# Re-basing the SBUF layout of the working region and giving the transposed attention probabilities a new home

A Trainium2 kernel in raw Bass, reviewed for correctness before it was run.

## The reference

~~~python
import numpy as np
import jax
import jax.numpy as jnp
def _softmax(x, axis=-1):
    return jax.nn.softmax(x, axis=axis)
def _gelu(x):
    return jax.nn.gelu(x, approximate=True)
def _silu(x):
    return jax.nn.silu(x)
def _sigmoid(x):
    return jax.nn.sigmoid(x)
def _layernorm(x, axis=-1, eps=1e-05):
    m = jnp.mean(x, axis=axis, keepdims=True)
    v = jnp.var(x, axis=axis, keepdims=True)
    return (x - m) / jnp.sqrt(v + eps)
def _scatter_add(tgt, idx, src, axis=0):
    return tgt.at[idx].add(src)
def _segment_sum(src, seg, n):
    return jax.ops.segment_sum(src, seg, n)
kernel_name = 'mk_perceiver_d1_seqx_r2_feef65'
def setup_inputs(seed: int=0):
    np.random.seed(seed)
    _w = jnp.asarray
    def _rec_inputs():
        import jax
        import jax.numpy as jnp
        _rk = jax.random.key(seed)
        x = -0.0003929 + 0.9999 * jax.random.normal(jax.random.fold_in(_rk, 1), (1, 256, 512), jnp.float32)
        _lenS = 256 - jax.random.randint(jax.random.fold_in(_rk, 7), (1,), 0, max(1, 256 // 4) + 1, jnp.int32)
        _lenS2 = 25088 - jax.random.randint(jax.random.fold_in(_rk, 8), (1,), 0, max(1, 25088 // 4) + 1, jnp.int32)
        _ctx_1024P = jax.random.normal(jax.random.fold_in(_rk, 11), (1, 16, 512), jnp.float32)
        _ctx_1024c = jax.random.dirichlet(jax.random.fold_in(_rk, 511), 0.3 * jnp.ones((16,), jnp.float32), (1, 25088))
        _ctx_1024t = jnp.einsum('bsk,bkd->bsd', _ctx_1024c, _ctx_1024P)
        _ctx_1024t = _ctx_1024t * jax.lax.rsqrt(jnp.mean(jnp.square(_ctx_1024t)) + 1e-12) * 0.953939
        ctx_1024 = 4.13588e-05 + 0.999923 * (_ctx_1024t + 0.3 * jax.random.normal(jax.random.fold_in(_rk, 611), (1, 25088, 512), jnp.float32))
        return (x, ctx_1024)
    x, ctx_1024 = _rec_inputs()
    def _L0_xattn_setup():
        import jax, jax.numpy as jnp
        import numpy as np
        H = 512
        B = 8
        L_CHAR = 1024
        L_SUB = 512
        def _linear(x, W, b):
            return jnp.einsum('blh,oh->blo', x, W) + b
        def _interp_linear(x, out_len):
            L_in = x.shape[1]
            pos = (jnp.arange(out_len, dtype=x.dtype) + 0.5) * (L_in / out_len) - 0.5
            pos = jnp.clip(pos, 0.0, L_in - 1)
            lo = jnp.floor(pos).astype(jnp.int32)
            hi = jnp.minimum(lo + 1, L_in - 1)
            w = (pos - lo.astype(x.dtype))[None, :, None]
            return x[:, lo] * (1 - w) + x[:, hi] * w
        key = jax.random.key(seed)
        ks = jax.random.split(key, 18)
        s = 0.02
        inp = {'char_emb': jax.random.normal(ks[0], (B, L_CHAR, H), jnp.float32), 'subword_emb': jax.random.normal(ks[1], (B, L_SUB, H), jnp.float32)}
        names = ['Wq_c', 'Wk_s', 'Wv_s', 'Wq_s', 'Wk_c', 'Wv_c']
        for i, n in enumerate(names):
            inp[n] = jax.random.normal(ks[2 + 2 * i], (H, H), jnp.float32) * s
            inp['b' + n[1:]] = jax.random.normal(ks[3 + 2 * i], (H,), jnp.float32) * s
        inp['Wg'] = jax.random.normal(ks[14], (H, 2 * H), jnp.float32) * s
        inp['bg'] = jax.random.normal(ks[15], (H,), jnp.float32) * s
        return inp
    _L0_xattn_all = _L0_xattn_setup()
    _L0_xattn_in = {k: v for k, v in _L0_xattn_all.items() if k in ('Wq_c', 'bq_c', 'Wk_s', 'bk_s', 'Wv_s', 'bv_s', 'Wq_s', 'bq_s', 'Wk_c', 'bk_c', 'Wv_c', 'bv_c', 'Wg', 'bg')}
    del _L0_xattn_all
    def _L0_attn_setup():
        import jax, jax.numpy as jnp
        import numpy as np
        D_MODEL, D_K, D_V, N_HEADS = (512, 64, 64, 16)
        BATCH, N_CTX = (2, 1024)
        def half_causal_allowed(n):
            i = jnp.arange(n)[:, None]
            j = jnp.arange(n)[None, :]
            top = (i < n // 2) & (j < n // 2)
            bot = (i >= n // 2) & (j <= i)
            return top | bot
        key = jax.random.key(seed)
        ks = jax.random.split(key, 8)
        s_in = 1.0 / np.sqrt(D_MODEL)
        s_out = 1.0 / np.sqrt(D_V * N_HEADS)
        return {'x': jax.random.normal(ks[0], (BATCH, N_CTX, D_MODEL), jnp.float32), 'Wq': jax.random.uniform(ks[1], (D_MODEL, D_K * N_HEADS), jnp.float32, -s_in, s_in), 'bq': jax.random.uniform(ks[2], (D_K * N_HEADS,), jnp.float32, -s_in, s_in), 'Wk': jax.random.uniform(ks[3], (D_MODEL, D_K * N_HEADS), jnp.float32, -s_in, s_in), 'bk': jax.random.uniform(ks[4], (D_K * N_HEADS,), jnp.float32, -s_in, s_in), 'Wv': jax.random.uniform(ks[5], (D_MODEL, D_V * N_HEADS), jnp.float32, -s_in, s_in), 'bv': jax.random.uniform(ks[6], (D_V * N_HEADS,), jnp.float32, -s_in, s_in), 'Wo': jax.random.uniform(ks[7], (D_V * N_HEADS, D_MODEL), jnp.float32, -s_out, s_out)}
    _L0_attn_all = _L0_attn_setup()
    _L0_attn_in = {k: v for k, v in _L0_attn_all.items() if k in ('Wq', 'bq', 'Wk', 'bk', 'Wv', 'bv', 'Wo')}
    del _L0_attn_all
    def _L0_ffn_setup():
        import jax, jax.numpy as jnp
        import numpy as np
        H = 512
        I = 1024
        E = 32
        B, S = (4, 1024)
        def _grouped_mm(a, w, group_sizes):
            return jax.lax.ragged_dot(a, w, group_sizes)
        def _swiglu(x, gw, uw, dw):
            return jax.nn.silu(x @ gw) * (x @ uw) @ dw
        key = jax.random.key(seed)
        ks = jax.random.split(key, 8)
        scale = 0.02
        inp = {'hidden_states': jax.random.normal(ks[0], (B, S, H), dtype=jnp.float32), 'gate_w': jax.random.normal(ks[1], (H, E), dtype=jnp.float32) * scale, 'shared_gate_w': jax.random.normal(ks[2], (H, I), dtype=jnp.float32) * scale, 'shared_up_w': jax.random.normal(ks[3], (H, I), dtype=jnp.float32) * scale, 'shared_down_w': jax.random.normal(ks[4], (I, H), dtype=jnp.float32) * scale, 'routed_gate_w': jax.random.normal(ks[5], (E, H, I), dtype=jnp.float32) * scale, 'routed_up_w': jax.random.normal(ks[6], (E, H, I), dtype=jnp.float32) * scale, 'routed_down_w': jax.random.normal(ks[7], (E, I, H), dtype=jnp.float32) * scale}
        return inp
    _L0_ffn_all = _L0_ffn_setup()
    _L0_ffn_in = {k: v for k, v in _L0_ffn_all.items() if k in ('gate_w', 'shared_gate_w', 'shared_up_w', 'shared_down_w', 'routed_gate_w', 'routed_up_w', 'routed_down_w')}
    del _L0_ffn_all
    return {'x': x, 'ctx_1024': ctx_1024, 'L0_xattn_Wq_c': _L0_xattn_in['Wq_c'], 'L0_xattn_bq_c': _L0_xattn_in['bq_c'], 'L0_xattn_Wk_s': _L0_xattn_in['Wk_s'], 'L0_xattn_bk_s': _L0_xattn_in['bk_s'], 'L0_xattn_Wv_s': _L0_xattn_in['Wv_s'], 'L0_xattn_bv_s': _L0_xattn_in['bv_s'], 'L0_xattn_Wq_s': _L0_xattn_in['Wq_s'], 'L0_xattn_bq_s': _L0_xattn_in['bq_s'], 'L0_xattn_Wk_c': _L0_xattn_in['Wk_c'], 'L0_xattn_bk_c': _L0_xattn_in['bk_c'], 'L0_xattn_Wv_c': _L0_xattn_in['Wv_c'], 'L0_xattn_bv_c': _L0_xattn_in['bv_c'], 'L0_xattn_Wg': _L0_xattn_in['Wg'], 'L0_xattn_bg': _L0_xattn_in['bg'], 'L0_attn_Wq': _L0_attn_in['Wq'], 'L0_attn_bq': _L0_attn_in['bq'], 'L0_attn_Wk': _L0_attn_in['Wk'], 'L0_attn_bk': _L0_attn_in['bk'], 'L0_attn_Wv': _L0_attn_in['Wv'], 'L0_attn_bv': _L0_attn_in['bv'], 'L0_attn_Wo': _L0_attn_in['Wo'], 'L0_ffn_gate_w': _L0_ffn_in['gate_w'], 'L0_ffn_shared_gate_w': _L0_ffn_in['shared_gate_w'], 'L0_ffn_shared_up_w': _L0_ffn_in['shared_up_w'], 'L0_ffn_shared_down_w': _L0_ffn_in['shared_down_w'], 'L0_ffn_routed_gate_w': _L0_ffn_in['routed_gate_w'], 'L0_ffn_routed_up_w': _L0_ffn_in['routed_up_w'], 'L0_ffn_routed_down_w': _L0_ffn_in['routed_down_w']}
def reference(x, ctx_1024, L0_xattn_Wq_c, L0_xattn_bq_c, L0_xattn_Wk_s, L0_xattn_bk_s, L0_xattn_Wv_s, L0_xattn_bv_s, L0_xattn_Wq_s, L0_xattn_bq_s, L0_xattn_Wk_c, L0_xattn_bk_c, L0_xattn_Wv_c, L0_xattn_bv_c, L0_xattn_Wg, L0_xattn_bg, L0_attn_Wq, L0_attn_bq, L0_attn_Wk, L0_attn_bk, L0_attn_Wv, L0_attn_bv, L0_attn_Wo, L0_ffn_gate_w, L0_ffn_shared_gate_w, L0_ffn_shared_up_w, L0_ffn_shared_down_w, L0_ffn_routed_gate_w, L0_ffn_routed_up_w, L0_ffn_routed_down_w):
    import jax
    import jax.numpy as jnp
    def _L0_xattn_ref(char_emb, subword_emb, Wq_c, bq_c, Wk_s, bk_s, Wv_s, bv_s, Wq_s, bq_s, Wk_c, bk_c, Wv_c, bv_c, Wg, bg):
        import jax, jax.numpy as jnp
        import numpy as np
        H = 512
        B = 8
        L_CHAR = 1024
        L_SUB = 512
        def _linear(x, W, b):
            return jnp.einsum('blh,oh->blo', x, W) + b
        def _interp_linear(x, out_len):
            L_in = x.shape[1]
            pos = (jnp.arange(out_len, dtype=x.dtype) + 0.5) * (L_in / out_len) - 0.5
            pos = jnp.clip(pos, 0.0, L_in - 1)
            lo = jnp.floor(pos).astype(jnp.int32)
            hi = jnp.minimum(lo + 1, L_in - 1)
            w = (pos - lo.astype(x.dtype))[None, :, None]
            return x[:, lo] * (1 - w) + x[:, hi] * w
        h = char_emb.shape[-1]
        scale = 1.0 / jnp.sqrt(jnp.asarray(h, char_emb.dtype))
        Q_char = _linear(char_emb, Wq_c, bq_c)
        K_sub = _linear(subword_emb, Wk_s, bk_s)
        V_sub = _linear(subword_emb, Wv_s, bv_s)
        scores = jnp.einsum('bqh,bkh->bqk', Q_char, K_sub) * scale
        char2sub = jnp.einsum('bqk,bkh->bqh', jax.nn.softmax(scores, axis=-1), V_sub)
        Q_sub = _linear(subword_emb, Wq_s, bq_s)
        K_char = _linear(char_emb, Wk_c, bk_c)
        V_char = _linear(char_emb, Wv_c, bv_c)
        scores2 = jnp.einsum('bqh,bkh->bqk', Q_sub, K_char) * scale
        sub2char = jnp.einsum('bqk,bkh->bqh', jax.nn.softmax(scores2, axis=-1), V_char)
        L_char = char_emb.shape[1]
        if sub2char.shape[1] != L_char:
            sub2char = _interp_linear(sub2char, L_char)
        gate_in = jnp.concatenate([char2sub, sub2char], axis=-1)
        gate = jax.nn.sigmoid(jnp.einsum('blh,oh->blo', gate_in, Wg) + bg)
        return gate * char2sub + (1 - gate) * sub2char
    def _L0_attn_ref(x, Wq, bq, Wk, bk, Wv, bv, Wo):
        import jax, jax.numpy as jnp
        import numpy as np
        D_MODEL, D_K, D_V, N_HEADS = (512, 64, 64, 16)
        BATCH, N_CTX = (2, 1024)
        def half_causal_allowed(n):
            i = jnp.arange(n)[:, None]
            j = jnp.arange(n)[None, :]
            top = (i < n // 2) & (j < n // 2)
            bot = (i >= n // 2) & (j <= i)
            return top | bot
        b, n, _ = x.shape
        h, dk, dv = (N_HEADS, D_K, D_V)
        q = (x @ Wq + bq).reshape(b, n, h, dk).transpose(0, 2, 1, 3)
        k = (x @ Wk + bk).reshape(b, n, h, dk).transpose(0, 2, 1, 3)
        v = (x @ Wv + bv).reshape(b, n, h, dv).transpose(0, 2, 1, 3)
        scores = jnp.einsum('bhqd,bhkd->bhqk', q / jnp.sqrt(jnp.float32(dk)), k)
        allowed = half_causal_allowed(n)
        scores = jnp.where(allowed, scores, -jnp.inf)
        attn = jax.nn.softmax(scores, axis=-1)
        out = jnp.einsum('bhqk,bhkd->bhqd', attn, v)
        out = out.transpose(0, 2, 1, 3).reshape(b, n, h * dv)
        return out @ Wo
    def _L0_ffn_ref(hidden_states, gate_w, shared_gate_w, shared_up_w, shared_down_w, routed_gate_w, routed_up_w, routed_down_w):
        import jax, jax.numpy as jnp
        import numpy as np
        H = 512
        I = 1024
        E = 32
        B, S = (4, 1024)
        def _grouped_mm(a, w, group_sizes):
            return jax.lax.ragged_dot(a, w, group_sizes)
        def _swiglu(x, gw, uw, dw):
            return jax.nn.silu(x @ gw) * (x @ uw) @ dw
        b, s, h = hidden_states.shape
        x = hidden_states.reshape(-1, h)
        shared_out = _swiglu(x, shared_gate_w, shared_up_w, shared_down_w)
        logits = x @ gate_w
        topk_ids = jnp.argmax(logits, axis=-1)
        topk_val = jnp.max(logits, axis=-1)
        scores = jax.nn.sigmoid(topk_val)[:, None]
        xs = x * scores
        tokens_per_expert = jnp.zeros((E,), jnp.int32).at[topk_ids].add(1)
        order = jnp.argsort(topk_ids)
        sorted_x = xs[order]
        g = _grouped_mm(sorted_x, routed_gate_w, tokens_per_expert)
        u = _grouped_mm(sorted_x, routed_up_w, tokens_per_expert)
        d = _grouped_mm(jax.nn.silu(g) * u, routed_down_w, tokens_per_expert)
        inv = jnp.argsort(order)
        routed_out = d[inv]
        return (shared_out + routed_out).reshape(b, s, h)
    x = x + _L0_xattn_ref(_layernorm(x, axis=-1), ctx_1024, L0_xattn_Wq_c, L0_xattn_bq_c, L0_xattn_Wk_s, L0_xattn_bk_s, L0_xattn_Wv_s, L0_xattn_bv_s, L0_xattn_Wq_s, L0_xattn_bq_s, L0_xattn_Wk_c, L0_xattn_bk_c, L0_xattn_Wv_c, L0_xattn_bv_c, L0_xattn_Wg, L0_xattn_bg)
    x = x + _L0_attn_ref(_layernorm(x, axis=-1), L0_attn_Wq, L0_attn_bq, L0_attn_Wk, L0_attn_bk, L0_attn_Wv, L0_attn_bv, L0_attn_Wo)
    x = x + _L0_ffn_ref(_layernorm(x, axis=-1), L0_ffn_gate_w, L0_ffn_shared_gate_w, L0_ffn_shared_up_w, L0_ffn_shared_down_w, L0_ffn_routed_gate_w, L0_ffn_routed_up_w, L0_ffn_routed_down_w)
    return x
_drawn_inputs = setup_inputs
def setup_inputs(seed=0):
    import zlib
    import numpy as np
    out = dict(_drawn_inputs(seed))
    spreads = {}
    factors = {'L0_xattn_Wq_c': 6.737,
     'L0_xattn_bq_c': 8.0,
     'L0_xattn_Wk_s': 6.923,
     'L0_xattn_bk_s': 8.0,
     'L0_xattn_bv_s': 4.925,
     'L0_xattn_Wq_s': 8.0,
     'L0_xattn_bq_s': 8.0,
     'L0_xattn_Wk_c': 8.0,
     'L0_xattn_bk_c': 8.0,
     'L0_xattn_Wv_c': 4.007,
     'L0_xattn_bv_c': 5.114,
     'L0_xattn_Wg': 8.0,
     'L0_xattn_bg': 8.0,
     'L0_attn_Wq': 5.31,
     'L0_attn_bq': 8.0,
     'L0_attn_Wk': 5.319,
     'L0_attn_bk': 8.0,
     'L0_attn_bv': 3.492}
    for name, (base, spread) in spreads.items():
        noise = np.random.default_rng([zlib.crc32(name.encode()), seed]).standard_normal(out[name].shape)
        drawn = base * np.exp(spread * noise) if base else spread * noise
        out[name] = jnp.asarray(drawn.astype(out[name].dtype))
    for name, factor in factors.items():
        out[name] = (out[name] * factor).astype(out[name].dtype)
    return out
~~~

## The kernel before

This version failed with a data race:

~~~text
RaceCondition: Single-core race (core 0)
WRITE(wide3_161) without proper synchronization with prior op WRITE(patt_t_81) which is Activation instruction #314, but this WRITE is only synchronized with Activation instructions through #313. The current op is SDMA packets on HWDGE queue of SP (qSPDynamicHW) engines 0,1,2,3,4,5,6,7,8,9,10,11,12,13,14,15 (#246 on engine 0).
Prior Instruction I-3197 : ACT Activation wait:S[apt_in_psum]>=3 out=[dt.float32@patt_t_81_set+768:[[1536, 128], [1, 384]]] in=[dt.float32@ps_set:[[4096, 128], [1, 384]], 0, 1, 0] func=ActivationFunctionType.Copy  update:S[apt_ready]++1
Current Instruction I-388 :  SP DMACopy wait:S[va_in_psum]>=4 out=[dt.float32@wide3_161_set:[[4096, 128], [1, 4096]]] in=[dt.float32@in_r_gate_set+524288:[[4096, 128], [1, 4096]]] queue=qSPDynamicHW mode=Copy oob_is_err=True cce_op=AluOpType.bypass single_packet=False ant_dge_precooked=True  update:S[tile_loaded3]+=16
~~~

Parts that the change does not touch are left out, as marked.

~~~python
import concourse.bass as bass
from concourse import mybir
from contextlib import ExitStack
F32 = mybir.dt.float32
F32R = mybir.dt.float32r
BF16 = mybir.dt.bfloat16
I32 = mybir.dt.int32
ACT = mybir.ActivationFunctionType
ALU = mybir.AluOpType
AX_X = mybir.AxisListType.X
P = 128
D = 512
NQ = 256
NK = 25088
HC = D // P
QT = NQ // P
BLK = 512
NB = NK // BLK
NS = NB // 2
Q = 32
G = P // Q
KT = BLK // P
NSEL = 2 * NQ
NH = 16
DK = 64
DA = NH * DK
AC = DA // P
HB = 4
SB = 3
E = 32
FI = 1024
IC = FI // P
SLOT = 32
OV = NQ // SLOT - 1
RING = 2
NR = 8
NSH = 12
JG = P // SLOT
GW = FI // JG
XSCALE = float(D) ** -0.5
ASCALE = float(DK) ** -0.5
EPS = 1e-5
LOWEST = -3.0e38
MASKED = -1.0e30
assert NB * BLK == NK and NB % 2 == 1 and NS % 2 == 0 and (E - NSH) % RING == 0 and NSEL == HC * P
class Chain:
    def __init__(self, eng, sem):
        self.eng, self.sem, self.n, self.i, self.per = eng, sem, 0, None, 0
    def __call__(self, ins):
        self.n += 1
        ins.then_inc(self.sem, 1)
        self.eng.wait_ge(self.sem, self.n if self.i is None else self.i * self.per + self.n)
    def enter(self, i, per):
        self.i, self.per, self.mark = i, per, self.n
    def leave(self, trips):
        assert self.n - self.mark == self.per, self.n - self.mark
        self.n, self.i = self.mark + self.per * trips, None
def perceiver_layer(nc, a):
    with ExitStack() as ctx:
        LOW = 16512
        RINGB = 81888
        WB = D * FI * 4 // P
        def at(name, shape, dt, offset):
            return nc.alloc_sbuf_tensor_at(name, shape, dt, offset=offset)
        cursor = [LOW]
        def place(name, shape, dt=F32):
            size = 4 if dt in (F32, F32R, I32) else 2
            for s in shape[1:]:
                size *= s
            t = at(name, shape, dt, cursor[0])
            cursor[0] += (size + 31) // 32 * 32
            assert cursor[0] <= RINGB, (name, cursor[0])
            return t
        ident = place("ident", [P, P])
        identb = place("identb", [P, P], BF16)
        maskb = place("maskb", [P, P], BF16)
        ones = place("ones", [P, P])
        upper = place("upper", [P, P])
        iota32i = place("iota32i", [P, SLOT], I32)
        iota32 = place("iota32", [P, SLOT])
        slot_tab_i = place("slot_tab_i", [P, E + OV], I32)
        slot_tab = place("slot_tab", [P, E + OV])
        x = place("x", [P, QT, D])
        cols = place("cols", [P, 32])
        st = place("st", [P, 116])
        w_router = place("w_router", [P, HC, E])
        small = cursor[0] = (cursor[0] + 4095) // 4096 * 4096
        LOOPB = RINGB // 4096 * 4096
        acc = place("acc", [P, QT, D])
        pt_hi = place("pt_hi", [P, 2, QT * KT, P], F32R)
        q_hi = place("q_hi", [P, HC, NQ], F32R)
        q_lo = place("q_lo", [P, HC, NQ], F32R)
        s2c = place("s2c", [P, QT, D])
        s2c_t = place("s2c_t", [P, HC, NQ])
        w_gate2 = place("w_gate2", [P, HC, D])
        acc_t = at("acc_t", [P, HC, NQ], F32, small + 4096)
        c2s = at("c2s", [P, QT, D], F32, small + 16384)
        c2s_t = at("c2s_t", [P, HC, NQ], F32, small + 36864)
        gate = at("gate", [P, QT, D], F32, small)
        an = at("an", [P, QT, D], F32, small + 8192)
        a_t = at("a_t", [P, HC, NQ], F32, small + 12288)
        q_t = at("q_t", [P, AC, NQ], F32, small)
        o_t = at("o_t", [P, AC, NQ], F32, small)
        k_t = at("k_t", [P, AC, NQ], F32, small + 24576)
        va = at("va", [P, QT, DA], F32, small + 32768)
        rows = at("rows", [P, 5 * D], F32, small + 40960)
        patt = at("patt", [P, HB, 384], F32, small + 40960)
        patt_t = at("patt_t", [P, HB, 384], F32, small + 16384)
        assert small + 40960 + 5 * D * 4 <= LOOPB
        cursor[0] = small
        y = place("y", [P, QT, D])
        y_t = place("y_t", [P, HC, NQ])
        low_at = cursor[0]
        cursor[0] = low_at + 2 * WB
        h_t = place("h_t", [P, 2, NQ])
        slot_row = place("slot_row", [P, NQ])
        xg = place("xg", [P, HC, SLOT])
        gsel = place("gsel", [P, QT, SLOT])
        sg = place("sg", [P, GW])
        hh = place("hh", [P, GW])
        hh_t = place("hh_t", [P, IC, SLOT])
        dd = place("dd", [P, D])
        scat_at = cursor[0]
        scat = place("scat", [P, NQ])
        slot_rep = at("slot_rep", [P, QT, P], F32, scat_at)
        cmp = place("cmp", [P, E, OV])
        eo_i = place("eo_i", [P, 8], I32)
        logits = place("logits", [P, QT, E])
        onehot = place("onehot", [P, QT, E])
        scaled_hot = place("scaled_hot", [P, QT, E])
        ahead = place("ahead", [P, QT, E])
        more_hot = place("more_hot", [P, QT, SLOT])
        iota_m = place("iota_m", [P, E])
        counts, extra, before, upto0, upto1 = (place(n, [P, E])[:, :] for n in
                                               ("counts", "extra", "before", "upto0", "upto1"))
        pre = [upto0, upto1]
        thr = place("thr", [P, OV])[:, :]
        eo = place("eo", [P, OV + 1])[:, :]
        tsel = place("tsel", [P, QT, OV])[:, :, :]
        tok = place("tok", [P, 10 * QT])
        maxlog, tscale, eidm, rank, passes, tile_no, rem, is_more, s_first, s_more = (
            tok[:, k * QT:(k + 1) * QT] for k in range(10))
        kb = HC * BLK * 4
        ctt = [at(f"ctt{k}", [P, HC, BLK], F32, LOOPB + k * kb) for k in range(2)]
        ctt_lo = [at(f"ctt_lo{k}", [P, HC, BLK], F32R, LOOPB + k * kb) for k in range(2)]
        ctt_hi = [at(f"ctt_hi{k}", [P, HC, BLK], F32R, LOOPB + (2 + k) * kb) for k in range(2)]
        nat = [at(f"nat{k}", [P, KT, D], F32, LOOPB + (4 + k) * kb) for k in range(2)]
        nat_lo = [at(f"nat_lo{k}", [P, KT, D], F32R, LOOPB + (4 + k) * kb) for k in range(2)]
        nat_hi = [at(f"nat_hi{k}", [P, KT, D], F32R, LOOPB + (6 + k) * kb) for k in range(2)]
        end_nat = at("end_nat", [P, KT, D], F32, LOOPB + kb)
        end_nat_lo = at("end_nat_lo", [P, KT, D], F32R, LOOPB + kb)
        end_nat_hi = at("end_nat_hi", [P, KT, D], F32R, LOOPB + 3 * kb)
        pexp = at("pexp", [P, 2, QT * KT, P], F32, LOOPB + 8 * kb)
        turned = at("turned", [P, G, 2, QT * KT, Q], F32, LOOPB + 9 * kb)
        end_pt_hi = at("end_pt_hi", [P, QT * KT, P], F32R, LOOPB + 9 * kb)
        end_pt_lo = at("end_pt_lo", [P, QT * KT, P], F32R, LOOPB + 9 * kb + 4096)
        pt = at("pt", [P, G, 2, QT * KT, Q], F32, LOOPB + 10 * kb)
        pt_lo = at("pt_lo", [P, 2, QT * KT, P], F32R, LOOPB + 11 * kb)
        xn = at("xn", [P, QT, D], F32, RINGB + 10 * kb)
        c_t = at("c_t", [P, HC, NQ], F32, small + 20480)
        bias2 = at("bias2", [P, NQ], F32, small + 24576)
        bqs_rep = at("bqs_rep", [P, HC, P], F32, small + 25600)
        o = RINGB + 11 * kb
        qc_t = at("qc_t", [P, HC, NQ], F32, o)
        kc_t = at("kc_t", [P, HC, NQ], F32, o + 4096)
        o = RINGB + 12 * kb
        sc2 = at("sc2", [P, 4, NQ], F32, o)
        pavg = at("pavg", [P, QT, NQ], F32, o + 4096)
        pavg_t = at("pavg_t", [P, QT, NQ], F32, o + 6144)
        o = RINGB + 13 * kb
        kq_t = at("kq_t", [P, HC, NQ], F32, o)
        vc = at("vc", [P, QT, D], F32, o + 4096)
        o = RINGB + 12 * kb
        w_qc, w_ks, w_kc, w_qs, w_vc, sel_t = (at(n, [P, HC, D], F32, o + k * kb) for k, n in
                                              enumerate(("w_qc", "w_ks", "w_kc", "w_qs", "w_vc", "sel_t")))
        w_vs = at("w_vs", [P, HC, D], F32, LOOPB + 2 * kb)
        w_gate1 = at("w_gate1", [P, HC, D], F32, LOOPB)
        w_q = at("w_q", [P, HC, DA], F32, RINGB + 2 * 3 * WB)
        w_k = at("w_k", [P, HC, DA], F32, RINGB + (2 * 3 + 1) * WB)
        w_v = at("w_v", [P, HC, DA], F32, RINGB + (2 * 3 + 2) * WB)
        w_o = at("w_o", [P, AC, D], F32, RINGB + 2 * 3 * WB)
        wg_shared = at("wg_shared", [P, HC, FI], F32, RINGB)
        wu_shared = at("wu_shared", [P, HC, FI], F32, RINGB + WB)
        wd_shared = at("wd_shared", [P, IC, D], F32, RINGB + 2 * WB)
        tile_at = [RINGB + 3 * WB, RINGB + 4 * WB, RINGB + 5 * WB, low_at, RINGB + 7 * WB, RINGB + 8 * WB, low_at + WB, RINGB + 6 * WB]
        wide = [at(f"wide{p}", [P, HC, FI], F32, tile_at[p]) for p in range(NR)]
        deep = [at(f"deep{p}", [P, IC, D], F32, tile_at[p]) for p in range(NR)]
        ring_homes = [(0, 1, 2), (7, 4, 5)]
        ps = ctx.enter_context(nc.psum_tensor("ps", [P, 8, 512], F32))
        def bank(k, n=1):
            return ps[:, k, :] if n == 1 else ps[:, k:k + n, :]
        b_qc, b_kc, b_ks, b_qs = cols[:, 0:4], cols[:, 4:8], cols[:, 8:12], cols[:, 12:16]
        b_q, b_k = cols[:, 16:24], cols[:, 24:32]
        r_vc, r_vs, r_g, r_v = rows[:, 0:D], rows[:, D:2 * D], rows[:, 2 * D:3 * D], rows[:, 3 * D:5 * D]
        names = """
        x_loaded0 x_loaded1 cols_loaded rows_loaded wqc_loaded wks_loaded wkc_loaded wqs_loaded wvc_loaded sel_loaded
        wg2_loaded wg1_loaded wvs_loaded nat_loaded0 nat_loaded1 ctt_loaded0 ctt_loaded1 end_nat_loaded strips_stored pt_loaded watt_loaded wo_loaded
        gsh_loaded ush_loaded dsh_loaded
        tile_loaded0 tile_loaded1 tile_loaded2 tile_loaded3 tile_loaded4 tile_loaded5 tile_loaded6 tile_loaded7
        wr_loaded out_stored
        identb_made ident_made consts_made pool_step dve_step act_step
        var_ready sd_ready
        xn_ready ct_in_psum ct_ready0 ct_ready1 qc_in_psum qc_ready kc_in_psum kc_ready qk_in_psum cb_in_psum
        cb_ready qhi_ready qlo_ready rep_ready bias2_in_psum bias2_ready kq_in_psum kq_ready vc_in_psum vc_ready
        sc2_in_psum sc2_taken neg2_ready p2_ready pavg_ready pavgt_in_psum pavgt_ready s2ct_in_psum s2ct_ready
        s2c_in_psum s2c_ready
        nat_hi_ready nat_lo_ready ctt_hi_ready ctt_lo_ready scores_ready bias_ready exp_ready alpha_ready
        turned_ready end_pt_in_psum pt_hi_ready pt_lo_ready products_done end_products acc_ready
        acct_in_psum acct_ready c2s_in_psum c2s_ready c2st_in_psum c2st_ready gate_in_psum z_ready
        gate_ready an_ready at_in_psum at_ready qa_in_psum qa_ready ka_in_psum ka_ready
        va_in_psum va_ready
        as_in_psum abias_ready aexp_ready aprob_ready apt_in_psum apt_ready aot_in_psum aot_ready ao_in_psum
        y_ready yt_in_psum yt_ready logits_in_psum maxlog_ready token_scale_ready onehot_ready ranks_in_psum counts_in_psum
        sh_gate_in_psum sh_up_in_psum sh_silu_ready sh_h_ready sh_down_done
        gsel_ready gather_in_psum slotrep_ready slotrow_in_psum slotrow_ready
        xg_ready gate_done silu_ready up_done h_ready ht_ready down_done d_ready scat_ready
        scatter_done overflow_known out_ready last_loaded0 last_loaded1 down_part d_part piece_done cleared
        """.split()
        s = {n: ctx.enter_context(nc.semaphore(n)) for n in names}
        x_loaded = [s["x_loaded0"], s["x_loaded1"]]
        nat_loaded = [s["nat_loaded0"], s["nat_loaded1"]]
        ctt_loaded = [s["ctt_loaded0"], s["ctt_loaded1"]]
        tile_loaded = [s["tile_loaded0"], s["tile_loaded1"], s["tile_loaded2"], s["tile_loaded3"],
                       s["tile_loaded4"], s["tile_loaded5"], s["tile_loaded6"], s["tile_loaded7"]]
        def cell(k, n=1):
            return st[:, k:k + n]
        stats, mv, rstd = cell(0, 12), cell(12, 4), cell(16, 2)
        cb, mrun, nbias, dmax = cell(18, 2), [cell(20, 2), cell(22, 2)], cell(24, 2), cell(28, 2)
        alpha, lrun = [cell(32, 2), cell(34, 2)], cell(40, 2)
        bmax, btop = cell(100, 4), cell(104, 2)
        rsum = [cell(108, 4), cell(112, 4)]
        lrec, max2, neg2, sum2, rec2 = cell(42, 2), cell(44, 4), cell(48, 4), cell(52, 4), cell(80, 4)
        amax, aneg, asum, arec = ([cell(k + 2 * m, 2) for m in range(HB)] for k in (60, 68, 84, 92))
        var, sd, newt, eps = cell(76, 2), cell(78, 2), cell(58, 2), cell(26, 1)
        strips = nc.dram_tensor("strips", (P, G, 2 * QT * KT * Q), F32, kind="Internal").ap()
        block = ctx.enter_context(nc.Block())
        head_bank = [6, 7, 2]
        def turn_place(e, k):
            return (3 * e + k) % NR
        def turn_count(e, k):
            return ((3 * e + k) // NR + 1) * 16
        def turns_at(p):
            return [i for i in range(3 * NSH) if i % NR == p]
        side = [slice(h * D // 2, (h + 1) * D // 2) for h in range(2)]
        def down_bank(h):
            return 3 - h
        def piece_bank(h, t):
            return 6 + t if h == 0 else t
        def tile_view(p, k):
            return deep[p] if k == 2 else wide[p]
        shared_parts = [("up", 0)]
        for i in range(1, IC):
            shared_parts += [("gate", i), ("up", i), ("down", i - 1)]
        shared_parts += [("down", IC - 1)]
        shared_work = [tuple(shared_parts[2 * n:2 * n + 2]) for n in range(NSH)]
        def chunks(w, n=P):
            return w.rearrange("(c p) n -> p c n", p=n)
        def runs(w):
            return w.rearrange("(p c) n -> p (c n)", c=HC)
        def flat(t):
            return t[:, :, :].rearrange("p c n -> p (c n)")
        def every_fourth(t, k, c):
            return t[:, k, c:D:HC]
        @block.sync
        def _(sp):
            for t in range(QT):
                sp.dma_start(x[:, t, :], a["x"].rearrange("a (t p) d -> p (a t) d", p=P)[:, t, :]).then_inc(x_loaded[t], 16)
            sp.dma_start(flat(w_qc), runs(a["w_qc_t"])).then_inc(s["wqc_loaded"], 16)
            sp.dma_start(cols[:, :], a["bias_cols"]).then_inc(s["cols_loaded"], 16)
            sp.dma_start(flat(w_kc), runs(a["w_kc_t"])).then_inc(s["wkc_loaded"], 16)
            sp.dma_start(w_ks[:, :, :], chunks(a["w_ks"])).then_inc(s["wks_loaded"], 16)
            sp.dma_start(w_qs[:, :, :], chunks(a["w_qs"])).then_inc(s["wqs_loaded"], 16)
            def load_columns(b, par):
                sp.dma_start(ctt[par][:, :, :], chunks(a["ctx_t"])[:, :, bass.ds(b * BLK, BLK)]).then_inc(ctt_loaded[par], 16)
            def load_rows(b, dst, sem):
                sp.dma_start(dst[:, :, :], a["ctx_rows"][bass.ds(b * BLK, BLK), :].rearrange("(t p) d -> p t d", p=P)
                             ).then_inc(sem, 16)
            def spread(u):
                sp.wait_ge(s["turned_ready"], u * 2 + 2)
                for g in range(G):
                    sp.dma_start(strips.rearrange("(k j) g n -> j k g n", k=G)[:, :, g, :],
                                 turned[g * Q:(g + 1) * Q, :, :, :, :].rearrange("j k h w i -> j k (h w i)")
                                 ).then_inc(s["strips_stored"], 16)
                sp.wait_ge(s["strips_stored"], u * (16 * G) + 16 * G)
                sp.dma_start(pt[:, :, :, :, :].rearrange("p g h w i -> p (g h w i)"), strips.rearrange("p g n -> p (g n)")
                             ).then_inc(s["pt_loaded"], 16)
            def pair(u, last=False):
                sp.wait_ge(s["scores_ready"], u * 2 + 1)
                load_columns(u * 2 + 2, 0)
                sp.wait_ge(s["scores_ready"], u * 2 + 2)
                if last:
                    load_rows(NB - 1, end_nat, s["end_nat_loaded"])
                else:
                    load_columns(u * 2 + 3, 1)
                sp.wait_ge(s["products_done"], u * 2 - 1)
                load_rows(u * 2, nat[0], nat_loaded[0])
                spread(u)
                sp.wait_ge(s["products_done"], u * 2)
                load_rows(u * 2 + 1, nat[1], nat_loaded[1])
            load_columns(0, 0)
            load_columns(1, 1)
            sp.dma_start(sel_t[:, :, :], chunks(a["sel_t"])).then_inc(s["sel_loaded"], 16)
            load_rows(0, nat[0], nat_loaded[0])
            load_rows(1, nat[1], nat_loaded[1])
            sp.dma_start(flat(w_vc), runs(a["w_vc_t"])).then_inc(s["wvc_loaded"], 16)
            sp.dma_start(rows[:, :], a["bias_rows"].partition_broadcast(P)).then_inc(s["rows_loaded"], 16)
            sp.dma_start(w_gate2[:, :, :], chunks(a["w_g_t"][D:2 * D, :])).then_inc(s["wg2_loaded"], 16)
            sp.dma_start(flat(w_router), runs(a["w_router"])).then_inc(s["wr_loaded"], 16)
            sp.wait_ge(s["scores_ready"], 1)
            load_columns(2, 0)
# ... lines 311 to 416 left out
        def _(pe):
# ... lines 418 to 581 left out
            def c2s_tile(t):
                pe.wait_ge(s["acct_ready"], t + 1)
                pe.wait_ge(s["wvs_loaded"], 16)
                for c in range(HC):
                    last = mm(ps[:, t, :], acc_t[:, c, t * P:(t + 1) * P], w_vs[:, c, :], start=(c == 0), stop=(c == HC - 1))
                last.then_inc(s["c2s_in_psum"], 1)
            def c2s_transposes(t):
# ... lines 589 to 592 left out
            def gate1_tile(t):
                pe.wait_ge(s["c2st_ready"], t + 1)
                pe.wait_ge(s["wg1_loaded"], 16)
                for c in range(HC):
                    last = mm(ps[:, 2 + t, :], c2s_t[:, c, t * P:(t + 1) * P], w_gate1[:, c, :],
                              start=False, stop=(t == 0 and c == HC - 1))
                return last
# ... lines 600 to 661 left out
            def head_transposes(h):
                pe.wait_ge(s["aprob_ready"], h + 1)
                for k in range(3):
                    last = pe.transpose(ps[:, h % 2, k * P:(k + 1) * P], patt[:, h % HB, k * P:(k + 1) * P], ident[:, :])
                last.then_inc(s["apt_in_psum"], 1)
            def pair_products(c):
# ... lines 668 to 671 left out
                for o, h in heads:
                    mm(o[:, 0:NQ], va[:, 0, h * DK:(h + 1) * DK], patt_t[:, h % HB, 0:NQ], start=True, stop=True)
                for o, h in heads:
                    last = mm(o[:, P:NQ], va[:, 1, h * DK:(h + 1) * DK], patt_t[:, h % HB, NQ:NQ + P], start=False, stop=True,
                              skip_group_check=True)
                last.then_inc(s["aot_in_psum"], 1)
# ... lines 678 to 866 left out
        def _(act):
# ... lines 868 to 950 left out
            def acc_columns(t):
                act.wait_ge(s["acct_in_psum"], t + 1)
                act.activation(acc_t[:, :, t * P:(t + 1) * P], ps[:, 6 + t, :].rearrange("p (c n) -> p c n", n=P), ACT.Copy
                               ).then_inc(s["acct_ready"], 1)
            def c2s_columns(t):
                act.wait_ge(s["c2st_in_psum"], t + 1)
                act.activation(c2s_t[:, :, t * P:(t + 1) * P], ps[:, 4 + t, :].rearrange("p (c n) -> p c n", n=P), ACT.Copy
                               ).then_inc(s["c2st_ready"], 1)
            def gate_tile(t):
# ... lines 960 to 979 left out
            def head_exps(h):
                act.wait_ge(s["abias_ready"], h + 1)
                o, m = ps[:, head_bank[h % SB], :], h % HB
                act.activation(patt[:, m, 0:P], o[:, 0:P], ACT.Exp, bias=aneg[m][:, 0:1], scale=ASCALE,
                               accum_out=asum[m][:, 0:1])
                act.activation(patt[:, m, P:3 * P], o[:, P:3 * P], ACT.Exp, bias=aneg[m][:, 1:2], scale=ASCALE,
                               accum_out=asum[m][:, 1:2]).then_inc(s["aexp_ready"], 1)
            def head_probs_out(h):
                act.wait_ge(s["apt_in_psum"], h + 1)
                act.activation(patt_t[:, h % HB, :], ps[:, h % 2, 0:3 * P], ACT.Copy).then_inc(s["apt_ready"], 1)
            def pair_out(c):
                act.wait_ge(s["aot_in_psum"], c + 1)
# ... lines 992 to 1028 left out
        def _(dve):
# ... lines 1030 to 1248 left out
            def head_max(h):
                m, o = h % HB, ps[:, head_bank[h % SB], :]
                dve.wait_ge(s["as_in_psum"], h + 1)
                dve.reduce_max(amax[m][:, 0:1], o[:, 0:P], AX_X)
                step(dve.reduce_max(amax[m][:, 1:2], o[:, P:3 * P], AX_X))
                dve.tensor_scalar(aneg[m], amax[m], -ASCALE, None, ALU.mult).then_inc(s["abias_ready"], 1)
            def head_norm(h):
                m = h % HB
                dve.wait_ge(s["aexp_ready"], h + 1)
                step(dve.reciprocal(arec[m], asum[m]))
# ... lines 1259 to 1420 left out
def kernel(**inputs):
# ... lines 1422 to 1443 left out
    aps = {k: nc.dram_tensor(f"in_{k}", v.shape, mybir.dt.from_np(v.dtype), kind="ExternalInput").ap()
           for k, v in arrays.items()}
    aps["out"] = nc.dram_tensor("out", (1, NQ, D), F32, kind="ExternalOutput").ap()
# ... lines 1447 to 1450 left out
~~~

## The change

The first ring load into `wide[3]` is issued as soon as the value projections are done, and it overlapped `patt_t`, which the attention heads still write. The change moves `patt_t` above `rows`, into space that is dead once the gate weights have been used. To make it fit below `RINGB`, `small` drops its 4096-byte rounding and starts right after `w_router`. The loop operands from `pt_hi` onward stay on a 4096 boundary through a new base, `lined`, and `acc_t` and `c2s_t` follow that base.

~~~diff
--- before.py
+++ after.py
@@ -83,20 +83,21 @@
         x = place("x", [P, QT, D])
         cols = place("cols", [P, 32])
         st = place("st", [P, 116])
         w_router = place("w_router", [P, HC, E])
-        small = cursor[0] = (cursor[0] + 4095) // 4096 * 4096
+        small = cursor[0]
         LOOPB = RINGB // 4096 * 4096
         acc = place("acc", [P, QT, D])
+        cursor[0] = lined = (cursor[0] + 4095) // 4096 * 4096
         pt_hi = place("pt_hi", [P, 2, QT * KT, P], F32R)
         q_hi = place("q_hi", [P, HC, NQ], F32R)
         q_lo = place("q_lo", [P, HC, NQ], F32R)
         s2c = place("s2c", [P, QT, D])
         s2c_t = place("s2c_t", [P, HC, NQ])
         w_gate2 = place("w_gate2", [P, HC, D])
-        acc_t = at("acc_t", [P, HC, NQ], F32, small + 4096)
+        acc_t = at("acc_t", [P, HC, NQ], F32, lined)
         c2s = at("c2s", [P, QT, D], F32, small + 16384)
-        c2s_t = at("c2s_t", [P, HC, NQ], F32, small + 36864)
+        c2s_t = at("c2s_t", [P, HC, NQ], F32, lined + 32768)
         gate = at("gate", [P, QT, D], F32, small)
         an = at("an", [P, QT, D], F32, small + 8192)
         a_t = at("a_t", [P, HC, NQ], F32, small + 12288)
         q_t = at("q_t", [P, AC, NQ], F32, small)
@@ -104,10 +105,11 @@
         k_t = at("k_t", [P, AC, NQ], F32, small + 24576)
         va = at("va", [P, QT, DA], F32, small + 32768)
         rows = at("rows", [P, 5 * D], F32, small + 40960)
         patt = at("patt", [P, HB, 384], F32, small + 40960)
-        patt_t = at("patt_t", [P, HB, 384], F32, small + 16384)
+        patt_t = at("patt_t", [P, HB, 384], F32, small + 51200)
         assert small + 40960 + 5 * D * 4 <= LOOPB
+        assert small + 51200 + HB * 384 * 4 <= RINGB
         cursor[0] = small
         y = place("y", [P, QT, D])
         y_t = place("y_t", [P, HC, NQ])
         low_at = cursor[0]
~~~

## The check

The check is the build for the chip, then a run in the instruction-level simulator with its race detector on. The run must end, and the outputs must be finite and agree with the reference within bounds. The ways it can end:

A. it passes
B. a data race: two accesses to the same memory (SBUF, PSUM or DRAM) that nothing orders, a PSUM bank conflict among them
C. a semaphore race: a wait that different increments can meet, or an increment or clear that is not ordered with a wait and can change what the wait sees
D. deadlock or hang: instructions wait on each other for ever, whether the build finds the cycle, the simulator stops, or the run times out
E. NaN or inf turns up in an output or on the way
F. wrong values: finite, but they differ from the reference by more than the check allows
G. a read of memory that was never written or still holds another tile's data, or an access out of bounds
H. the build refuses the kernel: no space, an operand or instruction that the hardware rules do not allow, or a check of the builder such as low-precision accumulation
I. the chip stops the program with an error

## The review, before the run

**Addresses (bytes per partition).**
- The fixed tiles total 7840 bytes, so `w_router` ends at 16512 + 7840 = 24352.
- `small` moves from 24576 to 24352, and `lined` = 28672.
- `pt_hi` 28672–36864, `q_hi` 36864–40960, `q_lo` 40960–45056, `s2c` 45056–49152, `s2c_t` 49152–53248 and `w_gate2` 53248–61440 keep their old addresses.
- Everything still written as `small + k` slides down 224 bytes against them. Aliases that used to coincide exactly now straddle a neighbour.

**The reported race.** `wide[3]` starts at `low_at` = 32544 and ends at 48928. `patt_t` is now 75552–81696, so the two are disjoint. `k_t` starts at 48928 and `q_t`/`o_t` end at 32544, both exactly adjacent. `an`, `a_t` and `c2s` are dead by `va_in_psum` >= 4. This race is closed.

**`patt_t`'s new home.**
- `rows` ends at 75552, and 81696 <= 81888, so both asserts hold.
- It covers part of `w_gate1` (from 77824). PE's gate matmuls precede the transposes that raise `apt_in_psum`, which orders ACT's write.
- It also covers `cmp`, `logits`, `iota_m`, `counts` and `tok`. Routing data follows the attention output. `iota_m` and `thr` are safe only if they are not built during the heads, and that code is not shown.

**Straddles that look harmless.**
- `c2s` (40736) over `q_hi`'s tail: written after the last scores.
- `an` over `acc_t`'s tail: `acc_t` was read before `c2s_in_psum`.
- `a_t` over `pt_hi`'s tail: the products are finished.
- `k_t` (48928) over `s2c`'s tail: K follows the layernorm, which follows the mix.
- `c2s_t` (61440–65536) over `rows` from 65312: only 56 floats of `r_vc`, used for `vc` long before.
- `bias2` under `s2c`'s tail: `s2c` follows the second softmax.

**Least trusted: `c_t`.** `c_t = at("c_t", ..., small + 20480)` was 45056, exactly `s2c`, which is written late. It is now 44832–48928, and `q_lo` occupies 40960–45056. The overlap is 224 bytes: `q_lo[:, 3, 200:256]` lies on `c_t[:, 0, 0:56]`.

The lifetimes overlap too. `c_t` is the transposed normalised input for the Q, K and V projections on the latent side; `w_qc`, `w_kc` and `w_vc` share the `runs` layout. `q_lo` comes out of `qk_in_psum`. `vc` sits at `RINGB + 13*kb + 4096`, over the second half of `w_ks`, so it is meant to be written after the `qk` product has consumed `w_ks`. The `w_vc` load is queued behind both `ctt` loads, `sel_t` and both `nat` loads. The semaphore list also places `qlo_ready` before `vc_in_psum`. So `q_lo` is almost certainly stored before PE reads `c_t` for `vc`.

For tokens 0–55, one of the four 128-deep contraction chunks of V is then multiplied by split residuals instead of normalised x. With `Wv_c` at std about 0.08, V has std about 1.8 and the error is about 0.9. The second softmax has logits of std about 13, so it is sharp, and many selected rows will pick a damaged token. The error passes through `1 - gate` into x, far above rounding. All values stay finite.

**Race or wrong values.** PE must wait on `qlo_ready` before the first scores. The load order suggests that those scores precede `vc`. Then the `q_lo` write is ordered before PE's `c_t` read, the detector stays quiet and the output is wrong. If `vc` comes before the scores on PE and nothing else orders its `c_t` read against the `q_lo` write, the same overlap is reported as a race.

**Unchanged.** Semaphore counts, PSUM banks, loop trips and matmul flags are untouched. 24352 is a multiple of 32, so fp32 alignment, which the Trainium skill's SBUF page requires, holds. Every placed tile ends below `RINGB` (the last, `tok`, at 78496).

A 0.05, B 0.20, C 0.01, D 0.01, E 0.01, F 0.69, G 0.02, H 0.01, I 0.00

Forecast: F

## The result

The version read memory that it had not written, or went out of bounds.

~~~text
RuntimeError: Attempt to read data for sbuf tensor c_t_133 (id: 90) accessed memory that's potentially conflicting with
  - q_lo_65 (line 64, 
~~~

## The repair

A later version passed the same check. Against the failing version:

~~~diff
--- before.py
+++ after.py
@@ -153,21 +153,21 @@
         end_nat_lo = at("end_nat_lo", [P, KT, D], F32R, LOOPB + kb)
         end_nat_hi = at("end_nat_hi", [P, KT, D], F32R, LOOPB + 3 * kb)
         pexp = at("pexp", [P, 2, QT * KT, P], F32, LOOPB + 8 * kb)
         turned = at("turned", [P, G, 2, QT * KT, Q], F32, LOOPB + 9 * kb)
         end_pt_hi = at("end_pt_hi", [P, QT * KT, P], F32R, LOOPB + 9 * kb)
         end_pt_lo = at("end_pt_lo", [P, QT * KT, P], F32R, LOOPB + 9 * kb + 4096)
         pt = at("pt", [P, G, 2, QT * KT, Q], F32, LOOPB + 10 * kb)
         pt_lo = at("pt_lo", [P, 2, QT * KT, P], F32R, LOOPB + 11 * kb)
         xn = at("xn", [P, QT, D], F32, RINGB + 10 * kb)
-        c_t = at("c_t", [P, HC, NQ], F32, small + 20480)
-        bias2 = at("bias2", [P, NQ], F32, small + 24576)
-        bqs_rep = at("bqs_rep", [P, HC, P], F32, small + 25600)
+        c_t = at("c_t", [P, HC, NQ], F32, lined + 16384)
+        bias2 = at("bias2", [P, NQ], F32, lined + 20480)
+        bqs_rep = at("bqs_rep", [P, HC, P], F32, lined + 21504)
         o = RINGB + 11 * kb
         qc_t = at("qc_t", [P, HC, NQ], F32, o)
         kc_t = at("kc_t", [P, HC, NQ], F32, o + 4096)
         o = RINGB + 12 * kb
         sc2 = at("sc2", [P, 4, NQ], F32, o)
         pavg = at("pavg", [P, QT, NQ], F32, o + 4096)
         pavg_t = at("pavg_t", [P, QT, NQ], F32, o + 6144)
         o = RINGB + 13 * kb
         kq_t = at("kq_t", [P, HC, NQ], F32, o)
~~~

## Why

**The fault.** The change lowers `small` from the rounded 24576 to 24352, the plain end of `w_router`:

`small = cursor[0]`

The placed tiles from `pt_hi` to `w_gate2` keep their old addresses, because the cursor is rounded up again into `lined` = 28672. Every alias still written as `small + k` therefore moves down 224 bytes against them. `acc_t` and `c2s_t` were re-based on `lined`. This alias was not:

`c_t = at("c_t", [P, HC, NQ], F32, small + 20480)`

- `q_lo` occupies 40960–45056 and `s2c` 45056–49152, as before.
- `c_t` was 24576 + 20480 = 45056, exactly the home of `s2c`. It is now 44832–48928.
- Bytes 44832–45056 belong to both. They are `q_lo[:, 3, 200:256]` and `c_t[:, 0, 0:56]`.

**How the message comes about.** The simulator names `c_t_133` as the tensor being read and `q_lo_65` as the one it conflicts with, which matches this overlap. The order that fits is: `c_t` is written, `q_lo` is then stored over its first 56 columns, and `c_t` is read again. The likely late reader is the `vc` projection. The `w_vc` load is issued after the first context blocks, and `qlo_ready` stands before `vc_in_psum` in the list of semaphores. The two names are separate tensors, and in that order the shared bytes were last written through the other one, so the read is refused. The message shows no unordered access.

**The repair.** It re-bases three aliases on `lined`:

- `c_t` returns to 28672 + 16384 = 45056, so it ends its overlap with `q_lo`. This line removes the fault itself. It separates the bytes and does not merely quiet the checker, and the repaired version passed the whole check, values included.
- `bias2` moves from 48928 to 49152, and `bqs_rep` from 49952 to 50176. Neither touched `q_lo`. There is another reason to move them: with `c_t` alone moved, its end at 49152 would lie 224 bytes inside `bias2`, and with `bias2` moved, its end at 50176 would lie 224 bytes inside `bqs_rep`. Whether those overlaps would have failed is not run. Moving all three restores the earlier addresses.

**Lines with no part in it.** The new home of `patt_t` at `small + 51200`, which answers the earlier race on `wide3_161`, does not reach `c_t` or `q_lo`. It is unchanged in the passing version. So are other straddles that the 224-byte shift made, such as `a_t` over the tail of `pt_hi`, and they passed; the one of `bias2` over the tail of `s2c` went away with the repair.

**Not settled.** The message is cut off and names no instruction, so the reader is inferred. The code that writes `c_t` and `q_lo` and issues the `vc` products is left out. The run stopped at the read, so how far the outputs would have been off is not run.

## On a chip

If the inferred order holds, it would do harm: the tensor engine would multiply 56 columns of split residuals in place of normalised input, and the first 56 tokens would get wrong finite values in whatever product reads them. This rests on the addresses in the code and on the simulator's message; no chip run is shown.

## The review in hindsight

The review found the fault to the byte. It put `c_t` at 44832–48928, gave the overlap as "`q_lo[:, 3, 200:256]` lies on `c_t[:, 0, 0:56]`", named `c_t` as least trusted, and argued that `q_lo` is stored before the last read of `c_t`. The repair confirms the place.

It then chose F and gave G 0.02. The step that went wrong is the last clause of "Then the `q_lo` write is ordered before PE's `c_t` read, the detector stays quiet and the output is wrong." For this overlap it weighed only the race detector and the final comparison. It did not ask whether the simulator lets a tensor read bytes last written under another tensor's name.

The printed code and ending G in the list pointed to this, given the order that the review had inferred. `c_t` comes from `at(...)` and `q_lo` from `place(...)`, which itself calls `at`, so they are two separate tensors at fixed offsets. With an ordered write through `q_lo` between the write and the read of `c_t`, that read is exactly a read of bytes that hold another tensor's data. That refusal happens at the read, before any output exists to compare.

## What to carry to other kernels

When a base address moves and some tiles stay behind on a rounded base, recompute the start and end of every alias built on the old base, and look for pairs that used to coincide or touch and now straddle. For aliases that sit end to end, check the neighbours too, since mending one alone can make it overlap the next. For a hand-placed overlap whose write is ordered between the other tensor's write and read, expect the simulator, for most instructions that read it, to refuse the read itself, before any wrong value reaches an output.
